# A change to a kernel

A Trainium2 kernel in raw Bass. Each change is traced through the code before it is run; then its result is given, and at the end why.

## The inputs

The reference program's inputs, by name, type and shape:

~~~text
x: float32 [128, 64, 512]
adj: float32 [128, 64, 64]
L0_gnn_W1: float32 [1024, 512]
L0_gnn_b1: float32 [1024]
L0_gnn_gamma: float32 [1024]
L0_gnn_beta: float32 [1024]
L0_gnn_W2: float32 [512, 1024]
L0_gnn_b2: float32 [512]
L1_gnn_W1: float32 [512, 512]
L1_gnn_b1: float32 [512]
L1_gnn_W2: float32 [512, 512]
L1_gnn_b2: float32 [512]
L1_gnn_W3: float32 [512, 512]
L1_gnn_b3: float32 [512]
L2_gnn_Wv: float32 [512, 512]
L2_gnn_bv: float32 [512]
L2_gnn_aw: float32 [1024, 1]
L2_gnn_ab: float32 [1]
L2_gnn_Wk: float32 [3, 512, 512]
L2_gnn_bk: float32 [3, 512]
L3_gnn_W: float32 [512, 1024]
~~~

## The kernel

This version passes the check below. Parts that the changes do not touch are left out, as marked.

~~~python
from contextlib import ExitStack
import numpy as np
import concourse.bass as bass
from concourse import mybir
P = 128
SLOTS = 4
F32 = mybir.dt.float32
F32R = mybir.dt.float32r
ALU = mybir.AluOpType
ACT = mybir.ActivationFunctionType
AX_X = mybir.AxisListType.X
EPS_LN = 1e-5
# ... lines 13 to 108 left out
        ("fin", 0), ("c21", 1), ("fin", 1), ("fin", 2), ("mixed", 2), ("fin", 3), ("ag", 3), ("mixed", 3),
    ]
ORDERS = [order_hyper(), order_gcn(), order_diffuse(), order_mean()]
LAST = [last_hyper(), last_gcn(), last_diffuse(), last_mean()]
# ... lines 113 to 118 stand in the diff
FINAL = [(3, op, j) for j in range(2) for op in ("B21", "T1", "T2", "T3", "B22", "T4")]
STEPS = EARLY + LATE + FINAL
OPERAND_AT = {step: (1 + q // 4, q % 4) for q, step in enumerate(EARLY)}
# ... lines 122 to 136 left out
def graph_stack(nc, x, adj, adj_t, w0a, w0b, gamma_c, b0a, beta_c, b0b, w1, b1, wv_t, bv_c, aw_c, ab, wk, bk, w3_t, out):
    rows, F = x.shape
    N = adj.shape[1]
    HID = w0a.shape[1]
    TILES = rows // P
    GROUPS = TILES // SLOTS
    KB = F // P
    assert 2 * N == P and HID == 2 * F and F == 512 and TILES % SLOTS == 0
    with ExitStack() as ctx:
        def sb(name, shape, dt=F32):
            return ctx.enter_context(nc.sbuf_tensor(name, shape, dt))
        def sem(name):
            return ctx.enter_context(nc.semaphore(name))
        def sems(prefix, names):
            return {k: sem(prefix + k) for k in names.split()}
        w_hi = sb("w_hi", [P, 6, KB, F], F32R)
        w_lo = sb("w_lo", [P, 6, KB, F], F32R)
        raw = sb("raw", [P, RAW, F])
        x_in = sb("x_in", [P, SLOTS, F])
        x_res = sb("x_res", [P, SLOTS, F])
        normed = sb("normed", [P, SLOTS, F])
        wide = sb("wide", [P, SLOTS, HID])
# ... lines 159 to 162 left out
        adj_in = sb("adj_in", [P, SLOTS, P])
# ... lines 164 to 171 left out
        beta_bc = sb("beta_bc", [P, F])
        vj_bc = sb("vj_bc", [P, F])
        vi_bc = sb("vi_bc", [P, F])
        bk_bc = sb("bk_bc", [P, F])
        ident = sb("ident", [P, P])
        ones = sb("ones", [P, P])
        block_ones = sb("block_ones", [P, P], F32R)
        aw_sum = sb("aw_sum", [P, KB])
        cols = sb("cols", [P, 29])
        gamma_col, beta_col = cols[:, 0:8], cols[:, 8:16]
        bv_col, aw_col, ab_col = cols[:, 16:20], cols[:, 20:28], cols[:, 28:29]
# ... lines 183 to 186 left out
        stats = sb("stats", [P, SLOTS, 12])
# ... lines 188 to 201 left out
        deg = sb("deg", [P, 8, SLOTS])
# ... lines 203 to 205 left out
        ps = ctx.enter_context(nc.psum_tensor("ps", [P, SLOTS, 2, F], F32))
# ... lines 207 to 226 left out
        def edges(u):
            return wide[:, 2 * u:2 * u + 2, F:F + P]
        def scores_at(u):
            return blocks(ps[:, 2 * u + 1, 0, 0:2 * P])
        def transitions_at(u):
            return blocks(ps[:, 2 * u + 1, 0, 2 * P:F])
        def halves(t):
            both = ps[:, t, :, :].rearrange("p a (k h n) -> p (a k) h n", h=2, n=P)
# ... lines 235 to 255 stand in the diff
        sw = sems("w_", "made hi lo")
        xres_loaded = [sem(f"xres_loaded{t}") for t in range(SLOTS)]
        def n(g, t):
            return g * SLOTS + t + 1
# ... lines 260 to 267 left out
        def wait_pair(eng, done, step, layer, g, u, before=0):
            steps = IN_PAIR[done]
            eng.wait_ge((s2 if done == "seeded" else sp2)[done],
# ... lines 271 to 275 left out
        def first(g):
            return isinstance(g, int) and g == 0
        FULL = GROUPS - 1
        layer_blocks = [
            [(PLACE[0][u], k, w0a[k * P:(k + 1) * P, u * F:(u + 1) * F]) for u in range(2) for k in range(KB)]
            + [(PLACE[0][2 + u], k, w0b[(u * KB + k) * P:(u * KB + k + 1) * P, :]) for u in range(2) for k in range(KB)],
            [(PLACE[1][c], k, w1[c][k * P:(k + 1) * P, :]) for c in range(3) for k in range(KB)],
        ]
        split_blocks = [b for blocks in layer_blocks for b in blocks]
        block_end = [sum(len(b) for b in layer_blocks[:layer + 1]) for layer in range(2)]
        BETA0 = 2 * KB
        def wait_split(eng, blocks):
            by_vector = min(blocks, block_end[0]) // 2
# ... lines 289 to 300 stand in the diff
            return max(i for i, load in enumerate(LOADS) if load == (layer, name, j) and (STEPS[step] in LATE) == (8 <= i < 16))
        def source(i):
            layer, op, j = LOADS[i]
            if op == "W0":
                return wk[0, j * P:(j + 1) * P, :]
            row = (2 * (op[1] == "2") + j) * P
            if layer == 2:
                return wk[2 - (op[2] == "2"), row:row + P, :]
            return w3_t[(op[2] == "1") * F + row:(op[2] == "1") * F + row + P, :]
# ... lines 310 to 317 stand in the diff
                return (vecs[:, 2, :], beta_bc[:])[op == "T2"] if layer == 2 else normed[:, 1 if op == "T1" else 3, :]
            return raw_of(load_of(step))
        def made_by(step):
            return sum(op[0] == "T" for layer, op, j in STEPS[:step + 1])
        def staged(layer, g, place):
            if not isinstance(g, int):
                return None
            return STAGING.get((layer, -1 if g == FULL else g), {}).get(place)
        def wait_operand(eng, layer, op):
            eng.wait_ge(sw["lo"], STEPS.index((layer, op, 3 if op == "W0" else 1)) + 1)
# ... lines 328 to 339 left out
        def _(sp):
            def load_x(layer, g, t):
                if layer == 3 or layer == 2 and not first(g):
                    sp.wait_ge(sp2["tr"], nt(layer, g, t) - SLOTS)
                    if layer == 2 or first(g):
                        sp.wait_ge(s2["s_j"], nt(layer, g, t) - SLOTS)
                        sp.wait_ge(s2["s_p"], nt(layer, g, t) - SLOTS)
                elif layer > 0 or not first(g):
                    sp.wait_ge(s["resid"], nl(layer, g, t) - SLOTS)
                if layer > 0:
                    sp.wait_ge(x_stored[t], 16 * ((layer - 1) * GROUPS + 1) + 16 * g)
                src = (x_tiles if layer == 0 else out_tiles)[bass.ds(g * SLOTS + t, 1)]
                sp.dma_start(x_in[:, t, :], src.rearrange("n p f -> p (n f)")).then_inc(x_loaded[t], 16)
            def load_adj(layer, g):
                before = layer - 1 if first(g) else layer
                if before >= 0:
# ... lines 356 to 358 left out
                    else:
                        used = {1: s1["asplit_lo"], 2: s2["alpha"], 3: s3["asplit_lo"]}[before]
                        sp.wait_ge(used, groups_before * SLOTS * (3 if before == 2 else 1))
# ... lines 362 to 365 left out
                if layer == 3:
                    sp.wait_ge(s2["tt"] if first(g) else s3["deg"], 2 * GROUPS if first(g) else g * SLOTS)
                    for h in range(2):
                        sp.dma_start(wide[h * N:(h + 1) * N, :, F + h * N:F + (h + 1) * N],
                                     adj_rows[h, :, bass.ds(g * SLOTS, SLOTS), :]).then_inc(s["rows_loaded"], 16)
            def load_residual(layer, g, t):
                sp.wait_ge(x_stored[t], 16 * layer * GROUPS + 16 * g)
                sp.dma_start(x_res[:, t, :], out_tiles[bass.ds(g * SLOTS + t, 1)].rearrange("n p f -> p (n f)")
                             ).then_inc(xres_loaded[t], 16)
            def store_x(layer, g, t):
# ... lines 376 to 401 stand in the diff
                    load_adj(*nxt)
                if nxt[0] < 4:
                    for t in range(SLOTS):
                        load_x(*nxt, t)
# ... lines 406 to 414 left out
            for t in range(SLOTS):
                sp.wait_ge(x_stored[t], 16 * 4 * GROUPS)
        @block.tensor
        def _(pe):
# ... lines 419 to 422 left out
            def linear(bank, t, place, start=True, stop=True, **checks):
                for k in range(KB):
                    last = product(ps[:, t, bank, :], col_hi[:, t, k * P:(k + 1) * P], col_lo[:, t, k * P:(k + 1) * P],
                                   w_hi[:, place, k, :], w_lo[:, place, k, :],
                                   start=start and k == 0, stop=stop and k == KB - 1, **checks)
                return last
            def mix_transposed(t):
                for k in range(KB):
# ... lines 431 to 434 left out
                    last = nc.tensor.matmul(at[:, 0:P], row_lo[:, t, k * P:(k + 1) * P], adj_hi[:, t, :],
                                            start=False, stop=True, skip_group_check=True)
                return last
            def seventh(layer, bank, lhs_hi, lhs_lo, op, start=True):
                slot, half = bank
                for j in range(2):
                    place, k = OPERAND_AT[layer, op, j]
                    last = product(ps[:, slot, half, :], lhs_hi[:, j * P:(j + 1) * P], lhs_lo[:, j * P:(j + 1) * P],
# ... lines 443 to 448 left out
            def transposes(t, rows):
                for k in range(KB):
                    last = nc.tensor.transpose(ps[:, t, 0, k * P:(k + 1) * P], rows[:, k * P:(k + 1) * P], ident[:])
                return last
            def hyper(g, name, t, i):
                if name == "hyp":
                    pe.wait_ge(s0["binc"], i)
                    if not first(g):
                        pe.wait_ge(s["final"], i - SLOTS)
                    nc.tensor.matmul(ps[:, t, 0, 0:P + 2], inc_t[:, t, :], binc_w[:, t, :], start=True, stop=False)
                    nc.tensor.matmul(ps[:, t, 0, 0:P], inc_t[:, t, :], binc_lo[:, t, :], start=False, stop=True
                                     ).then_inc(s0["hyp"], 1)
# ... lines 461 to 477 stand in the diff
                    if first(g):
                        wait_split(pe, block_end[0])
                    linear(1, t, PLACE[0][2], stop=False).then_inc(s0["lina"], 1)
                if name == "linb":
                    pe.wait_ge(s0["trb_lo"], i)
                    linear(1, t, PLACE[0][3], start=False).then_inc(s0["linb"], 1)
                if name == "adjb":
                    pe.wait_ge(s0["rowb_lo"], i)
                    mix(0, t).then_inc(s0["adjb"], 1)
            def gcn(g, name, t, i):
                c = int(name[3])
                if name == "adj0":
                    pe.wait_ge(s["split_lo"], nl(1, g, t))
                    pe.wait_ge(s1["asplit_lo"], i)
                    pe.wait_ge(s["final"], nl(1, g, t) - SLOTS)
# ... lines 493 to 566 left out
            def diffuse(g, name, t, i):
                u = t // 2
                halved(2, g, name, t)
                if name == "sj":
# ... lines 571 to 574 left out
                    for h in range(2):
                        last = nc.tensor.transpose(scores_at(u)[:, h, :],
                                                   score[:, S_J, 2 * u + h:2 * u + h + 1].to_broadcast([P, P]), ident[:])
                    last.then_inc(s2["sj"], 1)
                if name == "tt":
                    u = t
                    pe.wait_ge(s2["alpha"], 6 * np_(2, g, u))
                    for h in range(2):
                        last = nc.tensor.transpose(transitions_at(u)[:, h, :], edge(2 * u + h), ident[:])
# ... lines 584 to 593 left out
                if name == "adj0":
                    pe.wait_ge(s2["row1_lo"], i)
                    mix(1, t, start=False).then_inc(s2["adj0"], 1)
# ... lines 597 to 603 left out
            WORK = [(hyper, ("hyp", "adj0", "lin1", "tra", "lina", "trb", "linb", "adjb")),
                    (gcn, ("adj0", "adj1", "adj2", "lin0", "lin1", "lin2")),
                    (diffuse, SEVEN + ("sj", "tt", "adj1", "lin0", "adj0")), (mean, SEVEN + ("ag",))]
            def body(layer, g, order):
                for name, t in order:
                    L, G = target(layer, g, name)
# ... lines 610 to 638 stand in the diff
        def _(act):
            def relu(out_ap, in_ap):
# ... lines 641 to 653 stand in the diff
                    wait_split(act, block_end[1])
                else:
                    act.wait_ge(sw["lo"], done)
                for i in range(start, end):
                    b = block_end[1] + i
                    act.dma_start(raw_of(i), source(i)).then_inc(raw_loaded[b % RAW], 16)
            def stage(step):
                layer, op, j = STEPS[step]
                place, k = OPERAND_AT[layer, op, j]
                if STEPS[step] in FINAL:
                    wait_pair(act, "products", TAKES[op][1], 2, FULL, 1)
# ... lines 665 to 673 left out
            def normalise(layer, g, t):
# ... lines 675 to 682 left out
                nc.scalar.activation((x_in if layer >= 2 else normed)[:, t, :], x_in[:, t, :], ACT.Relu, bias=shift[:, t:t + 1],
                                     scale=rstd[:, t:t + 1]).then_inc(s["norm"], 1)
            def split(layer, g, t):
# ... lines 686 to 693 left out
            def hyper(g, name, t, i):
                if name == "norm":
                    normalise(0, g, t)
                if name == "split":
                    split(0, g, t)
                if name == "hyp":
                    act.wait_ge(s0["hyp"], i)
                    if not first(g):
                        act.wait_ge(s0["dm_sum"], g)
                    nc.scalar.activation(adj_hi[:, t, :], ps[:, t, 0, 0:P], ACT.Copy,
                                         accum_out=deg[:, M_SUM, t:t + 1]).then_inc(s0["m_hi"], 1)
                if name == "adj0":
                    act.wait_ge(s0["adj0"], i)
                    copy(blocks(col_hi[:, t, :]), halves(t)[0]).then_inc(s0["adj0_hi"], 1)
                if name in ("tra", "trb"):
                    act.wait_ge(s0[name], i)
                    if name == "trb":
                        act.wait_ge(s0["lina"], i)
                    copy(col_hi[:, t, :], ps[:, t, 0, :]).then_inc(s0[name + "_hi"], 1)
                if name == "linb":
                    act.wait_ge(s0["linb"], i)
                    copy(row_hi[:, t, :], ps[:, t, 1, :]).then_inc(s0["rowb_hi"], 1)
                if name == "lin1":
                    act.wait_ge(s0["affine"], i)
                    relu(wide[:, t, :], wide[:, t, :]).then_inc(s0["relu2"], 1)
                if name == "midnorm":
                    act.wait_ge(s0["deviation2"], 3 * i)
                    nc.scalar.activation(wide[:, t, :], wide[:, t, :], ACT.Identity, bias=shift2[:, t:t + 1],
                                         scale=rstd2[:, t:t + 1]).then_inc(s0["norm2"], 1)
# ... lines 723 to 747 left out
            def halved(layer, g, name, t):
# ... lines 749 to 787 left out
                if name == "c21":
                    wait_pair(act, "products", "p4", layer, g, u)
                    copy(row_hi[:, b, :], ps[:, a, 1, :]).then_inc(sp2["row_hi"], 1)
            def diffuse(g, name, t, i):
                halved(2, g, name, t)
                u = t // 2
                if name == "score":
                    act.wait_ge(s2["s_p"], i)
                    part = normed[:, 2 * (t % 2) + 1, :]
                    nc.scalar.activation(part, part, ACT.Copy, accum_out=score[:, S_I, t:t + 1]).then_inc(s2["s_i"], 1)
                if name == "sj":
                    act.wait_ge(s2["leak"], np_(2, g, t))
                    nc.scalar.activation(edges(t), edges(t), ACT.Exp).then_inc(s2["exp"], 1)
                if name == "tt":
                    act.wait_ge(s2["tt"], np_(2, g, t))
# ... lines 803 to 809 stand in the diff
                        act.wait_ge(sp2["rowb_lo"], np_(2, g, u))
                    copy(ps[:, t, 1, :], bk_bc[:]).then_inc(s2["seeded"], 1)
                if name == "adj1":
                    act.wait_ge(s2["row1"], i)
                    copy(row_hi[:, t, :], c22_at(u) if t % 2 else c12_at(u)).then_inc(s2["row1_hi"], 1)
                if name == "adj0":
                    act.wait_ge(s2["adj0"], i)
                    relu(wide[:, t, 0:F], ps[:, t, 1, :]).then_inc(s2["relu"], 1)
            def mean(g, name, t, i):
# ... lines 819 to 823 left out
                if name == "asplit":
                    act.wait_ge(s["adj_loaded"], 32 * (3 * GROUPS + 1) + 32 * g)
                    if first(g):
                        act.wait_ge(s2["adj0"], n(FULL, t))
                    else:
                        act.wait_ge(s3["ag"], i - SLOTS)
                    copy(adj_hi[:, t, :], adj_in[:, t, :]).then_inc(s3["asplit_hi"], 1)
            WORK = [hyper, gcn, diffuse, mean]
# ... lines 832 to 838 stand in the diff
                    WORK[L](G, name.removesuffix("_n"), t, n(G, t))
                    if last and (name, t) == ("mid", 3):
                        for c in range(2):
                            act.dma_start(b0a_bc[:, c, :], b1[c].to_broadcast([P, F])).then_inc(s["b1_loaded"], 16)
                    if last and (name, t) in SPLIT_AFTER:
                        if b + 1 < block_end[1]:
                            start_block(act, b + 1)
                        split_weights(b)
                        b += 1
                    what = staged(layer, g, place)
                    if isinstance(what, str):
# ... lines 850 to 869 stand in the diff
        def _(dve):
            V = nc.vector
            def lo_of(out_ap, full, hi):
                return V.tensor_tensor(out_ap, full, f32(hi), ALU.subtract)
            def low_part(t, left, left_done, i):
                V.tensor_tensor(blocks(left), halves(t)[0], blocks(f32(col_hi[:, t, :])), ALU.subtract).then_inc(left_done, 1)
# ... lines 876 to 879 left out
            def statistics(layer, g, t):
                dve.wait_ge(x_loaded[t], 16 * (layer * GROUPS + 1) + 16 * g)
                V.bn_stats(stats[:, t, 0:6], x_in[:, t, :]).then_inc(s["stats"], 1)
                dve.wait_ge(s["stats"], nl(layer, g, t))
                carry_wait()
                V.bn_aggr(moments[:, t, :], stats[:, t, 0:6]).then_inc(s["moments"], 1)
            def hyper(g, name, t, i):
# ... lines 887 to 901 left out
                    V.tensor_copy(w_r[:, :, 0], w_sum[:]).then_inc(s0["w_hi"], 1)
# ... lines 903 to 944 left out
                if name == "lin1":
                    dve.wait_ge(s0["lin1"], i)
                    if first(g):
                        dve.wait_ge(s["vec_loaded"], 64)
                    else:
                        dve.wait_ge(s0["trb"], i - SLOTS)
                    V.scalar_tensor_tensor(wide[:, t, :], ps[:, t, :, :].rearrange("p a f -> p (a f)"),
                                           deg[:, D_OUT, t:t + 1], b0a_bc.rearrange("p a f -> p (a f)"),
                                           ALU.mult, ALU.add).then_inc(s0["affine"], 1)
                if name == "mid":
                    dve.wait_ge(s0["relu2"], i)
                    for h in range(2):
                        V.bn_stats(stats2[:, t, 6 * h:6 * h + 6], wide[:, t, h * F:(h + 1) * F]).then_inc(s0["stats2"], 1)
                    dve.wait_ge(s0["stats2"], 2 * i)
                    carry_wait()
                    V.bn_aggr(moments2[:, t, :], stats2[:, t, :]).then_inc(s0["moments2"], 1)
# ... lines 961 to 966 stand in the diff
                    dve.wait_ge(s0["rowb_hi"], i)
                    lo_of(row_lo[:, t, :], ps[:, t, 1, :], row_hi[:, t, :]).then_inc(s0["rowb_lo"], 1)
                if name == "adjb":
                    dve.wait_ge(s0["adjb"], i)
                    dve.wait_ge(s0["res_beta"], i)
                    V.scalar_tensor_tensor(x_res[:, t, :], ps[:, t, 0, :], deg[:, D_OUT, t:t + 1], x_res[:, t, :],
                                           ALU.mult, ALU.add).then_inc(s["final"], 1)
            def gcn(g, name, t, i):
                if name == "stats":
                    statistics(1, g, t)
                if name in ("adj0hi", "adj1hi", "adj2hi"):
                    dve.wait_ge(s1[name[:4] + "_hi"], i)
                    low_part(t, wide[:, t, F:HID], s1[name[:4] + "_left"], i).then_inc(s1[name[:4] + "_lo"], 1)
# ... lines 980 to 987 left out
                    V.tensor_tensor(x_res[:, t, :], ps[:, t, 1, :], x_res[:, t, :], ALU.add).then_inc(s["final"], 1)
# ... lines 989 to 1022 left out
            def diffuse(g, name, t, i):
# ... lines 1024 to 1044 left out
                if name == "alpha":
                    u, done = t, np_(2, g, t)
                    of = slice(2 * u, 2 * u + 2)
# ... lines 1048 to 1094 left out
            WORK = [hyper, gcn, diffuse, mean]
            def make(step):
# ... lines 1097 to 1108 left out
                elif op == "T3":
                    left, right = raws["B22"], raws["B12"]
                else:
                    dve.wait_ge(sw["made"], made_by(t2))
                    dve.wait_ge(sw["lo"], b21 + 1)
                    left, right = raws["B21"], full_of(t2)
                V.tensor_tensor(full_of(step), left, right, ALU.subtract).then_inc(sw["made"], 1)
# ... lines 1116 to 1176 stand in the diff
        def _(pool):
            Q = nc.gpsimd
            def lo_of(out_ap, full, hi):
                return Q.tensor_tensor(out_ap, full, f32(hi), ALU.subtract)
# ... lines 1181 to 1187 stand in the diff
                lo_of(w_lo[:, place, k, :], full_of(step), w_hi[:, place, k, :]).then_inc(sw["lo"], 1)
            def reciprocal_deviation(layer, g, t):
                pool.wait_ge(s["moments"], nl(layer, g, t))
                if layer > 0 or not first(g):
                    pool.wait_ge(s["norm"], nl(layer, g, t) - SLOTS)
                Q.tensor_tensor(var_eps[:, t:t + 1], moments[:, t, 1:2], eps_ln[:], ALU.add
# ... lines 1194 to 1196 left out
                Q.tensor_tensor(rstd[:, t:t + 1], var_eps[:, t:t + 1], half_neg, ALU.pow).then_inc(s["deviation"], 1)
# ... lines 1198 to 1200 left out
            def split(layer, g, t):
# ... lines 1202 to 1206 left out
            def hyper(g, name, t, i):
                if name == "stats":
                    reciprocal_deviation(0, g, t)
                if name == "split":
                    split(0, g, t)
                if name == "mid":
                    pool.wait_ge(s0["moments2"], i)
                    Q.tensor_tensor(var_eps2[:, t:t + 1], moments2[:, t, 1:2], eps_ln[:], ALU.add
                                    ).then_inc(s0["deviation2"], 1)
                    Q.tensor_tensor(neg_mean2[:, t:t + 1], moments2[:, t, 0:1], minus_one, ALU.mult)
                    pool.wait_ge(s0["deviation2"], 3 * i - 2)
                    Q.tensor_tensor(rstd2[:, t:t + 1], var_eps2[:, t:t + 1], half_neg, ALU.pow).then_inc(s0["deviation2"], 1)
                    pool.wait_ge(s0["deviation2"], 3 * i - 1)
                    Q.tensor_tensor(shift2[:, t:t + 1], neg_mean2[:, t:t + 1], rstd2[:, t:t + 1], ALU.mult
                                    ).then_inc(s0["deviation2"], 1)
                if name == "resid":
                    stored(0, g, t)
                    if first(g) and t == 0:
                        pool.wait_ge(s["vec_loaded"], 64)
                    pool.wait_ge(s["norm"], i)
                    Q.tensor_tensor(x_res[:, t, :], x_in[:, t, :], normed[:, t, :], ALU.add).then_inc(s["resid"], 1)
                    pool.wait_ge(s["resid"], i)
                    Q.tensor_tensor(x_res[:, t, :], x_res[:, t, :], b0b_bc, ALU.add).then_inc(s0["res_b"], 1)
# ... lines 1230 to 1252 left out
            def diffuse(g, name, t, i):
# ... lines 1254 to 1260 left out
                if name == "sj":
                    of = slice(2 * t, 2 * t + 2)
# ... lines 1263 to 1273 left out
                    Q.tensor_tensor(x_res[:, t, :], x_res[:, t, :], wide[:, t, 0:F], ALU.add).then_inc(s["final"], 1)
            def mean(g, name, t, i):
                halved(3, g, name, t)
                if name == "fin":
# ... lines 1278 to 1280 left out
                    Q.tensor_tensor(x_res[:, t, :], x_res[:, t, :], at, ALU.add).then_inc(s["final"], 1)
                if name == "asplit":
                    pool.wait_ge(s3["asplit_hi"], i)
                    lo_of(adj_lo[:, t, :], adj_in[:, t, :], adj_hi[:, t, :]).then_inc(s3["asplit_lo"], 1)
            WORK = [hyper, gcn, diffuse, mean]
            def body(layer, g, order):
                last = isinstance(g, int) and g == GROUPS - 1 and layer == 0
                b = block_end[0]
                for place, (name, t) in enumerate(order):
                    L, G = target(layer, g, name)
                    WORK[L](G, name.removesuffix("_n"), t, n(G, t))
                    if last and (name, t) in SPLIT_AFTER:
                        split_weights(b)
                        b += 1
# ... lines 1295 to 1301 stand in the diff
            Q.memset(wide[:, 0, F:F + P], 0.0)
            Q.memset(minus_one, -1.0)
            Q.memset(half_neg, -0.5).then_inc(s["pool_const"], 1)
            pool.wait_ge(s["pool_const"], 1)
            for h in range(2):
                Q.memset(wide[h * N:(h + 1) * N, 0, F + h * N:F + (h + 1) * N], 1.0).then_inc(s["pool_const"], 1)
# ... lines 1308 to 1327 stand in the diff
           L1_gnn_W2, L1_gnn_b2, L1_gnn_W3, L1_gnn_b3, L2_gnn_Wv, L2_gnn_bv, L2_gnn_aw, L2_gnn_ab, L2_gnn_Wk,
           L2_gnn_bk, L3_gnn_W):
    import concourse.bacc as bacc
# ... lines 1331 to 1333 left out
    def row(v):
# ... lines 1335 to 1358 left out
~~~

## The check

Each version is built for the chip and then run in the instruction-level simulator with its race detector on. The run must end, and the outputs must be finite and agree with the reference within bounds. A version can fail by a data race, a semaphore race, a deadlock, NaN or inf, wrong values, a read of memory that it has not written, or a refusal by the build. The simulator fills memory that was never written with NaN and refuses most reads of bytes that still belong to an earlier tile.

## Change 1, to the kernel above

~~~diff
--- before.py
+++ after.py
@@ -113,6 +113,10 @@
 SPLIT_AFTER = [("lin1", 1), ("lin1", 2), ("lin1", 3)] + [(f"tr{h}", t) for h in "ab" for t in range(SLOTS)] + [("linb", 3)]
 PLACE = [[0, 1, 2, 3], [4, 5, 0]]
 RAW = 4
+VECTORS_AT = ("lin1", 3)
+SECOND_AT = {"vector": {("mid", 0): (3,), ("lin1", 2): (5, 7)}, "pool": {("mid", 1): (4, 6)}}
+BETA_AT = {("lin1", 2): (4, 5, 6, 7)}
+SCORE_AT = {"vector": {("lin1", 2): (0, 1, 2, 3)}, "pool": {("mid", 3): (0,), ("lina", 0): (1,), ("stats_n", 1): (2,), ("stats_n", 3): (3,)}}
 QUARTERS = ("B11", "B12", "B21", "B22")
 EARLY = [(2, op, j) for j in range(2) for op in ("B21", "B11", "T1", "T2", "T3", "T4")]
 LATE = [(2, "W0", j) for j in range(4)] + [(2, "B22", j) for j in range(2)] + [(3, "B11", j) for j in range(2)]
@@ -235,21 +239,22 @@
             return both[:, :, 0, :], both[:, :, 1, :]
         def blocks(ap):
             return ap.rearrange("p (k n) -> p k n", n=P)
-        aw_spread, beta_spread = blocks(wide[:, 2, :]), blocks(wide[:, 3, :])
         def f32(ap):
             return ap.bitcast(F32)
         x_loaded = [sem(f"x_loaded{t}") for t in range(SLOTS)]
         x_stored = [sem(f"x_stored{t}") for t in range(SLOTS)]
         raw_loaded = [sem(f"raw_loaded{i}") for i in range(RAW)]
+        first_loaded = [sem(f"first_loaded{b}") for b in range(KB)]
+        second_loaded = [sem(f"second_loaded{h}") for h in range(2)]
         s = sems("", "adj_loaded rows_loaded stats moments deviation norm resid split_hi split_lo "
-                     "final raw_hi raw_lo raw_lo_v raw_scaled cols_loaded vec_loaded b1_loaded wv_loaded "
-                     "pool_const ready spread spread_used vec_const vec_out aw_sum const_cols const_sum bk_loaded bk_sum")
+                     "final raw_hi raw_lo raw_lo_v cols_loaded vec_loaded b1_loaded wv_loaded "
+                     "pool_const adj_clear ready column_sums scaled vi_sums vec_sums vec_const vec_out aw_sum const_cols const_sum bk_loaded")
         s0 = sems("l0_", "inc w_sum w_hi w_lo size binc hyp m_hi d_sum degree dm_sum "
                          "adj0 adj0_hi adj0_left adj0_lo lin1 affine relu2 stats2 moments2 deviation2 "
                          "norm2 tra tra_hi tra_lo lina trb trb_hi trb_lo linb rowb_hi rowb_lo adjb "
                          "res_b res_beta")
         s1 = sems("l1_", "asplit_hi asplit_lo " + " ".join(
-            f"adj{c} adj{c}_hi adj{c}_left adj{c}_lo lin{c} bias{c} row{c}_hi row{c}_lo" for c in range(3)))
+            f"adj{c} adj{c}_hi adj{c}_left adj{c}_lo lin{c}" + f" bias{c} row{c}_hi row{c}_lo" * (c < 2) for c in range(3)))
         s2 = sems("l2_", "s_j s_p s_i s_ib sj score leak exp alpha tt tt_hi tt_lo adj1 row1 row1_hi row1_lo seeded adj0 relu")
         s3 = sems("l3_", "asplit_hi asplit_lo deg deg_max deg_inv c12 ag mixed positive")
         sp2 = sems("pair_", "tr tr_hi tr_lo sums sum_hi sum_lo products copied corners row_hi rowa_lo rowb_lo")
@@ -289,12 +294,35 @@
             eng.wait_ge(s["raw_lo"], blocks - by_vector)
             if by_vector:
                 eng.wait_ge(s["raw_lo_v"], by_vector)
+        def block_at(b):
+            if RAW <= b < BETA0:
+                return (vj_bc[:], vi_bc[:], bk_bc[:], wide[:, 3, F:HID])[b - RAW]
+            if BETA0 <= b < BETA0 + SLOTS:
+                return x_res[:, b - BETA0, :]
+            return raw[:, b % RAW, :]
+        def vectors_of(g):
+            return (beta_bc,) if g == 0 else (bk_bc,) if g == 1 else (vj_bc, vi_bc)
+        def loads_before(b):
+            return (b - block_end[0]) // RAW
         def start_block(eng, b):
-            if b >= RAW:
+            if BETA0 + SLOTS <= b < block_end[0]:
+                wait_split(eng, b - BETA0 - SLOTS + 1)
+            elif b >= block_end[0] + RAW:
                 wait_split(eng, b - RAW + 1)
-            eng.dma_start(raw[:, b % RAW, :], split_blocks[b][2]).then_inc(raw_loaded[b % RAW], 16)
+            if b < BETA0:
+                loaded = first_loaded[b // 2]
+            elif b < block_end[0]:
+                loaded = second_loaded[(b - BETA0) // KB]
+            else:
+                loaded = raw_loaded[b % RAW]
+            eng.dma_start(block_at(b), split_blocks[b][2]).then_inc(loaded, 16)
         def wait_block(eng, b):
-            eng.wait_ge(raw_loaded[b % RAW], 16 * (b // RAW + 1))
+            if b < BETA0:
+                eng.wait_ge(first_loaded[b // 2], 32)
+            elif b < block_end[0]:
+                eng.wait_ge(second_loaded[(b - BETA0) // KB], 16 * KB)
+            else:
+                eng.wait_ge(raw_loaded[b % RAW], 16 * (loads_before(b) + 1))
         def load_of(step):
             layer, op, j = STEPS[step]
             name = {"T1": "B12", "T2": "B22", "T3": "B12", "T4": "B21"}.get(op, op)
@@ -310,8 +338,7 @@
         def raw_of(i):
             return raw[:, i % RAW, :]
         def wait_load(eng, i):
-            b = block_end[1] + i
-            eng.wait_ge(raw_loaded[b % RAW], 16 * (b // RAW + 1))
+            wait_block(eng, block_end[1] + i)
         def full_of(step):
             layer, op, j = STEPS[step]
             if op in ("T1", "T2"):
@@ -376,26 +403,22 @@
                 sp.wait_ge(s["final"], nl(layer, g, t))
                 sp.dma_start(out_tiles[bass.ds(g * SLOTS + t, 1)].rearrange("n p f -> p (n f)"), x_res[:, t, :]
                              ).then_inc(x_stored[t], 16)
-            for a, b, v in ((0, 8, gamma_c), (8, 16, beta_c), (16, 20, bv_c), (20, 28, aw_c)):
-                sp.dma_start(cols[:, a:b], v).then_inc(s["cols_loaded"], 16)
-            sp.dma_start(ab_col, ab.to_broadcast([P, 1])).then_inc(s["cols_loaded"], 16)
-            sp.wait_ge(s["ready"], 1)
+            load_x(0, 0, 0)
+            load_x(0, 0, 1)
+            sp.wait_ge(s["adj_clear"], 1)
             load_adj(0, 0)
-            for t in range(SLOTS):
-                load_x(0, 0, t)
-            for k in range(KB):
-                sp.dma_start(x_res[:, k, :], wv_t[k * P:(k + 1) * P, :]).then_inc(s["wv_loaded"], 16)
+            load_x(0, 0, 2)
+            load_x(0, 0, 3)
             for b in range(BETA0):
                 start_block(sp, b)
             for u in range(2):
                 sp.dma_start(b0a_bc[:, u, :], b0a[:, u * F:(u + 1) * F].to_broadcast([P, F])).then_inc(s["vec_loaded"], 16)
-            for b in range(BETA0, block_end[0]):
+            for b in range(BETA0, BETA0 + SLOTS):
                 start_block(sp, b)
             sp.dma_start(b0b_bc, b0b.to_broadcast([P, F])).then_inc(s["vec_loaded"], 16)
             sp.dma_start(b1_bc, b1[2].to_broadcast([P, F])).then_inc(s["vec_loaded"], 16)
-            sp.wait_ge(s["spread_used"], 1)
-            for c in range(3):
-                sp.dma_start(x_res[:, c, :], bk[c:c + 1, :].to_broadcast([P, F])).then_inc(s["bk_loaded"], 16)
+            for b in range(BETA0 + SLOTS, block_end[0]):
+                start_block(sp, b)
             def body(layer, g, order):
                 nxt = target(layer, g, "_n")
                 if nxt[0] < 2:
@@ -461,17 +484,19 @@
                 if name == "adj0":
                     pe.wait_ge(s0["d_sum"], i)
                     pe.wait_ge(s["split_lo"], nl(0, g, t))
-                    if first(g) and t == SLOTS - 1:
-                        pe.wait_ge(s["vec_out"], 2)
                     mix_transposed(t).then_inc(s0["adj0"], 1)
                 if name == "lin1":
                     pe.wait_ge(s0["adj0_lo"], i)
                     if first(g):
+                        wait_split(pe, KB)
+                    linear(0, t, PLACE[0][0])
+                    if first(g):
                         wait_split(pe, BETA0)
-                    linear(0, t, PLACE[0][0])
                     linear(1, t, PLACE[0][1]).then_inc(s0["lin1"], 1)
                 if name in ("tra", "trb"):
                     pe.wait_ge(s0["norm2"] if name == "tra" else s0["tra_lo"], i)
+                    if name == "tra" and t == 2 and isinstance(g, int):
+                        pe.wait_ge(s["vec_out"], 4 if g == FULL else g + 1)
                     transposes(t, wide[:, t, 0:F] if name == "tra" else wide[:, t, F:HID]).then_inc(s0[name], 1)
                 if name == "lina":
                     pe.wait_ge(s0["tra_lo"], i)
@@ -610,29 +635,29 @@
                     work, names = WORK[L]
                     if name.removesuffix("_n") in names:
                         work(G, name.removesuffix("_n"), t, n(G, t))
+                    if layer == 0 and isinstance(g, int) and g in (0, 1, FULL) and (name, t) == VECTORS_AT:
+                        vector_sums(g)
             pe.wait_ge(s["const_cols"], 1)
+            pe.wait_ge(s["ready"], 1)
             nc.tensor.matmul(ps[:, 1, 1, 0:1], ones[:], cj_tmp, start=True, stop=True).then_inc(s["const_sum"], 1)
-            pe.wait_ge(s["spread"], 1)
-            pe.wait_ge(s["wv_loaded"], 16 * KB)
-            for h in range(2):
-                for k in range(KB):
-                    last = nc.tensor.matmul(ps[:, 2, h, :], aw_spread[:, h * KB + k, :], x_res[:, k, :],
-                                            start=k == 0, stop=k == KB - 1)
-            last.then_inc(s["spread_used"], 1)
             pe.wait_ge(s["vec_const"], 1)
-            pe.wait_ge(s["vec_out"], 1)
+            def vector_sums(g):
+                pe.wait_ge(s0["affine"], n(g, 2))
+                if g == 1:
+                    pe.wait_ge(s["bk_loaded"], 16)
+                else:
+                    pe.wait_ge(s["column_sums"], 2 * KB if g == 0 else 3 * KB)
+                    if g:
+                        pe.wait_ge(s["vi_sums"], KB)
+                rows = 3 if g == 1 else P
+                for h, acc in enumerate(vectors_of(g)):
+                    nc.tensor.matmul(ps[:, 2, h, :], ones[0:rows, :], acc[0:rows, :], start=True, stop=True
+                                     ).then_inc(s["vec_sums"], 1)
             for t in range(SLOTS):
                 hyper(0, "hyp", t, n(0, t))
-            def beta_product(blocks_of_beta):
-                for j in blocks_of_beta:
-                    wait_block(pe, BETA0 + j)
-                    nc.tensor.matmul(ps[:, 3, 1, :], beta_spread[:, j, :], raw[:, (BETA0 + j) % RAW, :],
-                                     start=j == 0, stop=j == 2 * KB - 1).then_inc(s["spread_used"], 1)
-            pe.wait_ge(s["spread"], 2)
-            beta_product(range(KB))
-            for t in range(SLOTS - 1):
-                hyper(0, "adj0", t, n(0, t))
-            beta_product(range(KB, 2 * KB))
+            hyper(0, "adj0", 0, n(0, 0))
+            hyper(0, "adj0", 1, n(0, 1))
+            hyper(0, "adj0", 2, n(0, 2))
             for layer in range(4):
                 groups(pe, layer, body)
         @block.scalar
@@ -641,13 +666,15 @@
                 return nc.scalar.activation(out_ap, in_ap, ACT.Relu)
             def copy(out_ap, in_ap):
                 return nc.scalar.activation(out_ap, in_ap, ACT.Copy)
+            def scale_copy(out_ap, in_ap, col):
+                return nc.scalar.activation(out_ap, in_ap, ACT.Copy, scale=col)
             def split_weights(b):
                 place, k, _ = split_blocks[b]
+                wait_block(act, b)
                 if BETA0 <= b < block_end[0]:
-                    act.wait_ge(s["raw_scaled"], b - BETA0 + 1)
+                    scale_copy(w_hi[:, place, k, :], block_at(b), gamma_col[:, b - BETA0:b - BETA0 + 1]).then_inc(s["raw_hi"], 1)
                 else:
-                    wait_block(act, b)
-                copy(w_hi[:, place, k, :], raw[:, b % RAW, :]).then_inc(s["raw_hi"], 1)
+                    copy(w_hi[:, place, k, :], block_at(b)).then_inc(s["raw_hi"], 1)
             def load_weights(batch):
                 start, end, done = BATCHES[batch]
                 if batch == 0:
@@ -803,7 +830,7 @@
                     copy(pair_of(adj_hi, t), transitions_at(t)).then_inc(s2["tt_hi"], 1)
                 if name == "seed":
                     if first(g):
-                        act.wait_ge(s["bk_sum"], 2)
+                        act.wait_ge(s["vec_out"], 2)
                     if t % 2:
                         wait_pair(act, "corners", "c11", 2, g, u)
                     else:
@@ -832,7 +859,14 @@
             def body(layer, g, order):
                 last = isinstance(g, int) and g == GROUPS - 1 and layer == 0
                 b = block_end[0]
+                if layer == 0 and isinstance(g, int) and g == 1:
+                    wait_split(act, block_end[0])
+                    act.wait_ge(s["column_sums"], 2 * KB)
+                    for k in range(KB):
+                        act.dma_start(raw[:, k, :], wv_t[k * P:(k + 1) * P, :]).then_inc(s["wv_loaded"], 16)
+                    act.dma_start(bk_bc[0:3, :], bk).then_inc(s["bk_loaded"], 16)
                 if last:
+                    act.wait_ge(s["vi_sums"], KB)
                     start_block(act, b)
                 for place, (name, t) in enumerate(order):
                     L, G = target(layer, g, name)
@@ -850,20 +884,34 @@
                         load_weights(int(what.removeprefix("load")))
                     elif what is not None:
                         stage(what)
-            for b in range(SLOTS):
-                split_weights(b)
-            for t in range(SLOTS):
-                hyper(0, "norm", t, n(0, t))
-                hyper(0, "split", t, n(0, t))
-                split_weights(SLOTS + t)
-            for t in range(SLOTS):
-                hyper(0, "hyp", t, n(0, t))
-            for b in range(BETA0, BETA0 + KB):
-                split_weights(b)
-            for t in range(SLOTS - 1):
-                hyper(0, "adj0", t, n(0, t))
-            for b in range(BETA0 + KB, block_end[0]):
-                split_weights(b)
+            for a, b, v in ((0, 8, gamma_c), (8, 16, beta_c), (16, 20, bv_c), (20, 28, aw_c)):
+                act.dma_start(cols[:, a:b], v).then_inc(s["cols_loaded"], 16)
+            act.dma_start(ab_col, ab.to_broadcast([P, 1])).then_inc(s["cols_loaded"], 16)
+            hyper(0, "norm", 0, n(0, 0))
+            hyper(0, "split", 0, n(0, 0))
+            hyper(0, "norm", 1, n(0, 1))
+            hyper(0, "split", 1, n(0, 1))
+            hyper(0, "hyp", 0, n(0, 0))
+            hyper(0, "hyp", 1, n(0, 1))
+            split_weights(0)
+            split_weights(1)
+            hyper(0, "norm", 2, n(0, 2))
+            hyper(0, "split", 2, n(0, 2))
+            hyper(0, "hyp", 2, n(0, 2))
+            hyper(0, "hyp", 3, n(0, 3))
+            split_weights(2)
+            split_weights(3)
+            hyper(0, "adj0", 0, n(0, 0))
+            hyper(0, "norm", 3, n(0, 3))
+            hyper(0, "split", 3, n(0, 3))
+            split_weights(4)
+            hyper(0, "adj0", 1, n(0, 1))
+            split_weights(5)
+            split_weights(6)
+            split_weights(7)
+            hyper(0, "adj0", 2, n(0, 2))
+            for j in range(2 * KB):
+                split_weights(BETA0 + j)
             for layer in range(4):
                 groups(act, layer, body)
         @block.vector
@@ -961,6 +1009,8 @@
                 if name == "residb":
                     dve.wait_ge(s0["res_b"], i)
                     dve.wait_ge(s0["dm_sum"], g + 1)
+                    if first(g):
+                        dve.wait_ge(s["vec_out"], 1)
                     V.scalar_tensor_tensor(x_res[:, t, :], beta_bc[:], deg[:, DM_SUM, t:t + 1], x_res[:, t, :],
                                            ALU.mult, ALU.add).then_inc(s0["res_beta"], 1)
                 if name == "linb":
@@ -1116,61 +1166,73 @@
             def body(layer, g, order):
                 for place, (name, t) in enumerate(order):
                     L, G = target(layer, g, name)
-                    WORK[L](G, name.removesuffix("_n"), t, n(G, t))
+                    if not (first(g) and (name, t) == ("residb", 0)):
+                        WORK[L](G, name.removesuffix("_n"), t, n(G, t))
+                    if first(g) and (name, t) == ("residb", 1):
+                        WORK[L](G, "residb", 0, n(G, 0))
                     what = staged(layer, g, place)
                     if isinstance(what, int) and STEPS[what][1][0] == "T":
                         make(what)
+                    if layer == 0 and isinstance(g, int) and g in (0, 1, FULL) and (name, t) == VECTORS_AT:
+                        for h, acc in enumerate(vectors_of(g)):
+                            dve.wait_ge(s["vec_sums"], min(g, 2) + h + 1)
+                            V.tensor_copy(acc[:], ps[:, 2, h, :]).then_inc(s["vec_out"], 1)
+                    if layer == 0 and first(g):
+                        for j in BETA_AT.get((name, t), ()):
+                            beta_sum(j)
+                        for j in SECOND_AT["vector"].get((name, t), ()):
+                            split_weights(BETA0 + j)
+                    if layer == 0 and isinstance(g, int) and g == 1:
+                        for j in SCORE_AT["vector"].get((name, t), ()):
+                            dve.wait_ge(s["wv_loaded"], 16 * KB)
+                            column_sum(vj_bc, raw[:, j, :], aw_col[:, j:j + 1], 2 * KB + j)
+            def beta_sum(j):
+                wait_block(dve, BETA0 + j)
+                column_sum(beta_bc, block_at(BETA0 + j), beta_col[:, j:j + 1], j)
+            def column_sum(acc, of, col, step):
+                if step % (2 * KB) == 0:
+                    V.tensor_scalar(acc[:], of, col, None, ALU.mult).then_inc(s["column_sums"], 1)
+                else:
+                    dve.wait_ge(s["column_sums"], step)
+                    V.scalar_tensor_tensor(acc[:], of, col, acc[:], ALU.mult, ALU.add).then_inc(s["column_sums"], 1)
             def split_weights(b):
                 place, k, _ = split_blocks[b]
                 dve.wait_ge(s["raw_hi"], b + 1)
-                lo_of(w_lo[:, place, k, :], raw[:, b % RAW, :], w_hi[:, place, k, :]).then_inc(s["raw_lo_v"], 1)
+                if BETA0 <= b < block_end[0]:
+                    V.scalar_tensor_tensor(w_lo[:, place, k, :], block_at(b), gamma_col[:, b - BETA0:b - BETA0 + 1],
+                                           f32(w_hi[:, place, k, :]), ALU.mult, ALU.subtract).then_inc(s["raw_lo_v"], 1)
+                else:
+                    lo_of(w_lo[:, place, k, :], block_at(b), w_hi[:, place, k, :]).then_inc(s["raw_lo_v"], 1)
             dve.wait_ge(s["ready"], 1)
             V.tensor_copy(block_ones[:], wide[:, 0, F:F + P])
+            hyper(0, "stats", 0, n(0, 0))
             dve.wait_ge(s["cols_loaded"], 16 * 5)
             V.tensor_tensor(aw_sum[:], aw_col[:, 0:KB], aw_col[:, KB:2 * KB], ALU.add).then_inc(s["aw_sum"], 1)
+            hyper(0, "stats", 1, n(0, 1))
             dve.wait_ge(s["aw_sum"], 1)
             V.scalar_tensor_tensor(aw_sum[:], aw_sum[:], 1.0, bv_col, ALU.mult, ALU.mult, accum_out=cj_tmp
                                    ).then_inc(s["const_cols"], 1)
-            def spread_blocks(vector, spread):
-                for j in range(2 * KB):
-                    last = V.tensor_scalar(spread[:, j, :], ones[:], vector[:, j:j + 1], None, ALU.mult)
-                last.then_inc(s["spread"], 1)
-            spread_blocks(aw_col, aw_spread)
-            spread_blocks(beta_col, beta_spread)
+            for t in range(SLOTS):
+                hyper(0, "hprep", t, n(0, t))
+            hyper(0, "stats", 2, n(0, 2))
             dve.wait_ge(s["const_sum"], 1)
             V.tensor_tensor(c_bias, ps[:, 1, 1, 0:1], ab_col, ALU.add).then_inc(s["vec_const"], 1)
             for t in range(SLOTS):
-                hyper(0, "hprep", t, n(0, t))
-            hyper(0, "stats", 0, n(0, 0))
-            hyper(0, "stats", 1, n(0, 1))
-            for t in range(SLOTS):
                 hyper(0, "binc", t, n(0, t))
-            hyper(0, "stats", 2, n(0, 2))
             hyper(0, "stats", 3, n(0, 3))
-            split_weights(1)
-            split_weights(3)
-            dve.wait_ge(s["spread_used"], 1)
-            V.tensor_copy(vj_bc[:], ps[:, 2, 0, :])
-            V.tensor_copy(vi_bc[:], ps[:, 2, 1, :]).then_inc(s["vec_out"], 1)
-            split_weights(5)
             for t in range(SLOTS):
                 hyper(0, "hyp", t, n(0, t))
+            split_weights(1)
+            hyper(0, "deg", 0, n(0, 0))
+            split_weights(3)
+            hyper(0, "adj0hi", 0, n(0, 0))
+            split_weights(5)
+            hyper(0, "adj0hi", 1, n(0, 1))
             split_weights(7)
-            hyper(0, "deg", 0, n(0, 0))
-            def scale_blocks(blocks_of_gamma):
-                for j in blocks_of_gamma:
-                    b = BETA0 + j
-                    dve.wait_ge(s["spread_used"], j + 2)
-                    V.tensor_scalar(raw[:, b % RAW, :], raw[:, b % RAW, :], gamma_col[:, j:j + 1], None, ALU.mult
-                                    ).then_inc(s["raw_scaled"], 1)
-                    if j % KB == KB - 2:
-                        split_weights(b - 1)
-                split_weights(b)
-            scale_blocks(range(KB))
-            for t in range(SLOTS - 1):
-                hyper(0, "adj0hi", t, n(0, t))
-            scale_blocks(range(KB, 2 * KB))
-            V.tensor_copy(beta_bc[:], ps[:, 3, 1, :]).then_inc(s["vec_out"], 1)
+            hyper(0, "adj0hi", 2, n(0, 2))
+            for j in range(KB):
+                beta_sum(j)
+            split_weights(BETA0 + 1)
             for layer in range(4):
                 groups(dve, layer, body)
         @block.gpsimd
@@ -1181,7 +1243,12 @@
             def split_weights(b):
                 place, k, _ = split_blocks[b]
                 pool.wait_ge(s["raw_hi"], b + 1)
-                lo_of(w_lo[:, place, k, :], raw[:, b % RAW, :], w_hi[:, place, k, :]).then_inc(s["raw_lo"], 1)
+                if BETA0 <= b < block_end[0]:
+                    j = b - BETA0
+                    pool.wait_ge(s["column_sums"], j + 1)
+                    Q.tensor_scalar(block_at(b), block_at(b), gamma_col[:, j:j + 1], None, ALU.mult).then_inc(s["scaled"], 1)
+                    pool.wait_ge(s["scaled"], j // 2 + 1)
+                lo_of(w_lo[:, place, k, :], block_at(b), w_hi[:, place, k, :]).then_inc(s["raw_lo"], 1)
             def stage(step):
                 place, k = OPERAND_AT[STEPS[step]]
                 pool.wait_ge(sw["hi"], step + 1)
@@ -1295,7 +1362,23 @@
                     what = staged(layer, g, place)
                     if isinstance(what, int):
                         stage(what)
-            Q.memset(adj_in[:], 0.0)
+                    if layer == 0 and first(g):
+                        for j in SECOND_AT["pool"].get((name, t), ()):
+                            split_weights(BETA0 + j)
+                    if layer == 0 and isinstance(g, int) and g == 1:
+                        for j in SCORE_AT["pool"].get((name, t), ()):
+                            vi_sum(j)
+            def vi_sum(k):
+                pool.wait_ge(s["column_sums"], 2 * KB + k + 1)
+                if k == 0:
+                    Q.tensor_scalar(vi_bc[:], raw[:, 0, :], aw_col[:, KB:KB + 1], None, ALU.mult).then_inc(s["vi_sums"], 1)
+                else:
+                    Q.tensor_scalar(raw[:, k, :], raw[:, k, :], aw_col[:, KB + k:KB + k + 1], None, ALU.mult
+                                    ).then_inc(s["scaled"], 1)
+                    pool.wait_ge(s["scaled"], KB + k)
+                    pool.wait_ge(s["vi_sums"], k)
+                    Q.tensor_tensor(vi_bc[:], vi_bc[:], raw[:, k, :], ALU.add).then_inc(s["vi_sums"], 1)
+            Q.memset(adj_in[:], 0.0).then_inc(s["adj_clear"], 1)
             Q.memset(ones[:], 1.0)
             Q.memset(eps_ln[:], EPS_LN)
             Q.memset(ident[:], 0.0)
@@ -1308,20 +1391,22 @@
             pool.wait_ge(s["pool_const"], 3)
             Q.affine_select(out=ident[:], in_=ident[:], compare_op=ALU.not_equal, fill=1.0, base=0,
                             pattern=[[-1, P]], channel_multiplier=1).then_inc(s["ready"], 1)
+            hyper(0, "stats", 0, n(0, 0))
+            hyper(0, "stats", 1, n(0, 1))
+            hyper(0, "split", 0, n(0, 0))
+            hyper(0, "stats", 2, n(0, 2))
+            hyper(0, "split", 1, n(0, 1))
             split_weights(0)
+            hyper(0, "stats", 3, n(0, 3))
             split_weights(2)
-            for t in range(SLOTS):
-                hyper(0, "stats", t, n(0, t))
-            for t in range(SLOTS):
-                hyper(0, "split", t, n(0, t))
-                if t < 2:
-                    split_weights(SLOTS + 2 * t)
-            for b in range(BETA0, block_end[0], 2):
-                split_weights(b)
-            pool.wait_ge(s["bk_loaded"], 48)
-            Q.tensor_tensor(bk_bc[:], x_res[:, 0, :], x_res[:, 1, :], ALU.add).then_inc(s["bk_sum"], 1)
-            pool.wait_ge(s["bk_sum"], 1)
-            Q.tensor_tensor(bk_bc[:], bk_bc[:], x_res[:, 2, :], ALU.add).then_inc(s["bk_sum"], 1)
+            hyper(0, "split", 2, n(0, 2))
+            split_weights(4)
+            hyper(0, "split", 3, n(0, 3))
+            split_weights(6)
+            split_weights(BETA0)
+            split_weights(BETA0 + 2)
+            wait_split(pool, BETA0 + KB)
+            pool.wait_ge(s["column_sums"], KB)
             for layer in range(4):
                 groups(pool, layer, body)
 def kernel(x, adj, L0_gnn_W1, L0_gnn_b1, L0_gnn_gamma, L0_gnn_beta, L0_gnn_W2, L0_gnn_b2, L1_gnn_W1, L1_gnn_b1,
~~~

### Trace

1. The hunks in order.
 - New tables VECTORS_AT, SECOND_AT, BETA_AT, SCORE_AT place work inside the layer 0 orders.
 - The `aw_spread` and `beta_spread` aliases of `wide[:, 2:4]` go. Semaphores change: `first_loaded`, `second_loaded`, `adj_clear`, `column_sums`, `scaled`, `vi_sums` and `vec_sums` come; `raw_scaled`, `spread`, `spread_used`, `bk_sum` and the `bias2`/`row2_*` names go.
 - `block_at` is new; `start_block` and `wait_block` are rewritten.
 - SP loads x before adj, and drops its cols, wv and bk loads.
 - PE drops the spread matmuls and gains `vector_sums` into `ps[:, 2, h, :]`.
 - Act scales by gamma while splitting, and issues the cols, wv and bk loads.
 - DVE gains `column_sum` and moves `residb` 0.
 - Pool scales in place, adds `vi_sum`, and ends its prologue with two waits.

2. Homes of the blocks. With KB=4, BETA0=8, block_end=[16,28]: b=0..3 go to `raw[0..3]`, 4..7 to vj_bc, vi_bc, bk_bc and `wide[:, 3, F:HID]`, 8..11 to `x_res[0..3]`, 12..15 to `raw[0..3]` again. For b=12 `wait_split(eng, 1)` gives raw_lo>=1 (Pool's block 0); for b=15 `wait_split(4)` gives raw_lo>=2 and raw_lo_v>=2 (0,2 and 1,3). Each raw slot is free before its refill.

3. Load counts. `first_loaded[b // 2]` gets two DMAs and is waited at 32; `second_loaded[h]` gets four and is waited at 64. Both are full counts, so no DMA's early increments can stand in for another's, which the Trainium skill's DMA page warns of when DMAs in flight share a semaphore. `raw_loaded` now counts only b>=16: b=16 waits 16, and b=28 waits 16*(3+1)=64, after 16, 20, 24 and 28. This agrees with `raw_of(i)`, since 28%4=0.

4. Blocks 16..19 no longer wait in `start_block`. Is raw still in use? Act waits `vi_sums` 4 first. `vi_sum(k)` waits column_sums 2*KB+k+1, so Vector's read of `raw[k]` is past, and Pool's own read precedes its increment. Closed by `act.wait_ge(s["vi_sums"], KB)`.

5. Does Act read `gamma_col` without a cols_loaded wait? `hyper(0, "hyp", 0, ...)` on Act waits s0["hyp"]; PE's `hyp` waits binc; DVE issues binc after `dve.wait_ge(s["cols_loaded"], 16 * 5)`. Pool's gamma read follows column_sums>=1, also from DVE. Both are ordered.

6. Pool overwrites block 8+j by gamma. Act has read it (raw_hi>=b+1) and the beta sum too (column_sums>=j+1). `scaled` is 1,2,3,4 for j=0,2,4,6, as `j // 2 + 1` says. Later k=1,2,3 give 5,6,7, equal to `KB + k`. Vector handles odd j without scaling in place: block*gamma minus w_hi, the same product that Act rounded into w_hi. All operands are SBUF and pointer scalars are fp32 `[P, 1]`.

7. Beta order. Step 0 writes beta_bc, steps 1..7 wait column_sums>=step. Step 8 writes vj_bc, 9..11 accumulate. The first `vector_sums` waits 8, then ones.T @ acc sums the partitions on every row: the same sum as the spread matmul. For g==1, K=3 rows of bk_bc are summed after bk_loaded 16; for FULL it waits 12 and vi_sums 4. vec_sums reaches 1, 2, then 3 and 4; the DVE waits `min(g, 2) + h + 1` are 1, 2, 3, 4.

8. PSUM slot 2. `vector_sums` waits affine n(g, 2), so DVE's read of `ps[:, 2]` is over. The next PE writer, `tra` 2, waits vec_out 1, 2 or 4. DVE copies bank h=0 while PE may write h=1: different banks, so no collision by the skill's PSUM page. This needs integer g to be only 0, 1 and FULL, and FULL to exceed 1; `groups` is left out.

9. Old waits removed from PE: `vec_out` 2 before `adj0` 3 guarded the beta product in `ps[:, 3, 1]`, which no longer exists. `ready` now orders the ones memset before the const_sum matmul.

10. Block 7 in `wide[:, 3, F:HID]`: can a prologue step overwrite it? `lin1` 3 on DVE comes after PE's `wait_split(pe, BETA0)`. `hyper(0, "adj0hi", ...)` in the prologue runs t=0..2 only, and t=3 runs after DVE's own `split_weights(7)`, which waited raw_hi 8. No writer is too early.

11. vj_bc, vi_bc, bk_bc after holding blocks 4..6: Act's group 1 branch waits `wait_split(act, 16)` and column_sums 8 before issuing wv and bk. DVE starts vj_bc after wv_loaded 64, and Pool starts vi_bc after column_sums 9. Ordered.

12. Pool's prologue tail, `wait_split(pool, 12)`: raw_lo>=6 is Pool's own 0,2,4,6,8,10. raw_lo_v>=6 needs DVE's 1,3,5,7,9 and one more, block 11 at ("mid", 0) in the body. Is it a cycle? DVE's `mid` 0 needs relu2, affine and PE lin1, which need split_lo, given by Pool's four splits before the tail, and lo counts of 4 and 4. The item that needs Pool's body, `residb` 0, is put off until after `residb` 1. So no printed wait closes a cycle. The count means block 11 only if `mid` 0 precedes `lin1` 2 in the left-out order.

13. Pool's 12 and 14 at ("mid", 1) wait column_sums 5 and 7 from DVE's ("lin1", 2). PE's lina needs split 16, so lin1 2 must precede lina 0; SPLIT_AFTER lists every lin1 before tra, which agrees.

14. `residb` 0 after `residb` 1: `adjb` 0 waits res_beta>=1, which residb 1 now meets. Is x_res[0] finished? Both increments are DVE's, whose queue the skill calls strict FIFO. adjb 0 also waits PE's adjb, which waits rowb_lo from a DVE instruction. With linb 0 later than residb, that increment comes after residb 0 has written. The place of linb 0 is in left-out lines.

15. Prologue cycle check. Act adj0 0 needs PE adj0 0, hence d_sum and split_lo 1; Pool's split 0 needs Act's split 0, and Pool's stats 1 ahead of it needs DVE's stats 1. Pool stats 3 needs DVE stats 3, after binc, which is ahead of Act's sw 2. DVE hyp 3 needs Act hyp 3, after norm 2, which needs Pool stats 2. No loop appears.

16. Weighing: every printed new access has an ordering line. The riskiest is Pool's `resid` writing x_res over blocks 8..11, closed by `wait_split(pool, BETA0 + KB)` with column_sums 4, given the left-out order. The forecast is a pass, with the leftover doubt on a deadlock from the hidden orders.

Verdict before the run: it passes the check (chance of passing: 76 in 100).

### Result

The version passed the check.

## Why change 1 passed

A near version failed with a data race:

~~~text
PsumBankConflict: PSUM bank conflict (core 0): PE WRITE(ps) and the earlier DVE READ(ps) both use PSUM bank 4, partitions 0-31, and nothing orders them: the earlier instruction is DVE instruction #98 and engine PE is only synchronized with DVE instructions through #97.
Prior Instruction I-7241 : DVE TensorCopy wait:S[vec_sums]>=1 out=[dt.float32@beta_bc_set:[[512, 128], [1, 512]]] in=[dt.float32@ps_set+2048:[[4096, 128], [1, 512]]]  update:S[vec_out]++1
[cut]
~~~

From that version to this one:

~~~diff
--- before.py
+++ after.py
@@ -496,4 +496,6 @@
                 if name in ("tra", "trb"):
                     pe.wait_ge(s0["norm2"] if name == "tra" else s0["tra_lo"], i)
+                    if name == "tra" and t == 2 and isinstance(g, int):
+                        pe.wait_ge(s["vec_out"], 4 if g == FULL else g + 1)
                     transposes(t, wide[:, t, 0:F] if name == "tra" else wide[:, t, F:HID]).then_inc(s0[name], 1)
                 if name == "lina":
~~~

The weakest place is `ps[:, 2, h, :]`, which `vector_sums` borrows at `("lin1", 3)`. Its earlier use is closed by `pe.wait_ge(s0["affine"], n(g, 2))`, the later one by `pe.wait_ge(s["vec_out"], 4 if g == FULL else g + 1)` before the slot 2 `tra` transposes.

The near version lacks exactly that wait. Its message names the DVE TensorCopy that waits `vec_sums`>=1, reads ps at element 2048 and writes `beta_bc`. That is group 0's copy. Slot 2 times 1024 elements per slot is 2048, so bank 4, as the message says. The PE write is not named; it is likely `transposes(2, ...)`, which fills `ps[:, 2, 0, ...]`. PE was ordered with DVE through #97, one short of the copy, #98.

`vec_out` rises by one per copy, to 1 (group 0), 2 (group 1) and 4 (FULL, two vectors), so each threshold means the copies are done. The message gives the rule as the checker applies it; the Trainium skill's PSUM page says two engines on one bank and quadrant collide, and that software must guard by semaphore.

On a chip. No chip run of this version is shown, and a pass in the simulator leaves that open.

The trace in hindsight. The forecast was right. Step 8 decided it, naming the `tra` 2 wait and its values 1, 2 and 4.

Step 1 is too broad in "SP loads x before adj": only slots 0 and 1 are loaded first, and slots 2 and 3 follow `load_adj(0, 0)`.

Step 12 is false in "The item that needs Pool's body, `residb` 0": `residb` 1 also waits `res_b`, at 2, which Pool's body supplies.

Step 13 is false in "SPLIT_AFTER lists every lin1": it lists slots 1, 2 and 3, not 0.

Step 16 ranks Pool's `resid` riskiest; the near run broke at step 8's place.

Steps 8, 10, 12, 13 and 14 rested partly on left-out orders, `groups` or bodies. The pass settles, for the simulator, the doubts over integer groups, the Pool tail and the `residb` order.

To carry over. When a change borrows a PSUM bank for an extra matmul and copy, check both sides: that the previous reader is done before the matmul, and that the next PE writer of that bank waits for the copy, with a threshold recounted for each group.
